# A change to a kernel

A Trainium2 kernel in Tile for eight cores. Each change is traced through the code before it is run; then its result is given, and at the end why.

## The inputs

From the reference program:

~~~python
kernel_name = 'mk_vit_tower_d1_tok_img1024_r4_e381e9'
~~~

The reference program's inputs, by name, type and shape, before any split over the cores:

~~~text
x: bfloat16 [64, 3, 96, 96]
L0_tok_W: bfloat16 [256, 768]
L0_tok_b: bfloat16 [256]
L0_tok_cls_token: bfloat16 [1, 1, 256]
L0_tok_pos_embedding: bfloat16 [1, 37, 256]
L0_attn_Wq: bfloat16 [256, 1024]
L0_attn_bq: bfloat16 [1024]
L0_attn_Wk: bfloat16 [256, 1024]
L0_attn_bk: bfloat16 [1024]
L0_attn_Wv: bfloat16 [256, 1024]
L0_attn_bv: bfloat16 [1024]
L0_attn_Wo: bfloat16 [1024, 256]
L0_attn_bo: bfloat16 [256]
L0_ffn_q_node_w: bfloat16 [15, 256]
L0_ffn_q_node_b: bfloat16 [15]
L0_ffn_q_w1: bfloat16 [16, 256, 64]
L0_ffn_q_b1: bfloat16 [16, 64]
L0_ffn_q_w2: bfloat16 [16, 64, 256]
L0_ffn_q_b2: bfloat16 [16, 256]
L0_ffn_k_node_w: bfloat16 [15, 256]
L0_ffn_k_node_b: bfloat16 [15]
L0_ffn_k_w1: bfloat16 [16, 256, 64]
L0_ffn_k_b1: bfloat16 [16, 64]
L0_ffn_k_w2: bfloat16 [16, 64, 256]
L0_ffn_k_b2: bfloat16 [16, 256]
L0_ffn_v_node_w: bfloat16 [15, 256]
L0_ffn_v_node_b: bfloat16 [15]
L0_ffn_v_w1: bfloat16 [16, 256, 64]
L0_ffn_v_b1: bfloat16 [16, 64]
L0_ffn_v_w2: bfloat16 [16, 64, 256]
L0_ffn_v_b2: bfloat16 [16, 256]
~~~

## The kernel

This version passes the check below.

~~~python
import concourse.bass as bass
import concourse.tile as tile
from concourse import mybir
from concourse.masks import make_identity
from concourse.kernels.custom_comms.mesh import tile_mesh_allgather_device
BF = mybir.dt.bfloat16
F32 = mybir.dt.float32
I32 = mybir.dt.int32
AF = mybir.ActivationFunctionType
OP = mybir.AluOpType
AX = mybir.AxisListType
CORES = ("core_a", "core_b", "hbm")
FFN = ("q", "k", "v")
EPS = 1e-5
MAGIC, K1, K2 = float(0x5F1FFFF9), 2.38924456, 0.703952253
def input_shard_spec():
    return {"x": (CORES, None, None, None)}
def kernel(tc, ins, outs):
    nc = tc.nc
    out = outs[0][:]
    ins = {k: v[:] for k, v in ins.items()}
    vec, act, pe, pool, sp = nc.vector, nc.scalar, nc.tensor, nc.gpsimd, nc.sync
    p = "L0_tok_", "L0_attn_", "L0_ffn_"
    W, Wb, cls, pos = (ins[p[0] + n] for n in ("W", "b", "cls_token", "pos_embedding"))
    A = {n: ins[p[1] + n] for n in ("Wq", "bq", "Wk", "bk", "Wv", "bv", "Wo", "bo")}
    Fi = {f: {n: ins[f"{p[2]}{f}_{n}"] for n in ("node_w", "node_b", "w1", "b1", "w2", "b2")} for f in FFN}
    with tc.sbuf_pool(name="const", bufs=1) as cp, tc.sbuf_pool(name="work", bufs=2) as wp, \
            tc.psum_pool(name="ps", bufs=8) as pp:
        def psum(shape, dt, name):
            return pp.tile(shape, dt, name=name, tag="ps")
        xs = [cp.tile([72, 1536], BF, name=f"xs{h}") for h in range(2)]
        Ws = cp.tile([128, 2, 768], BF, name="Ws")
        rows = cp.tile([18, 128], BF, name="rows")
        posr = cp.tile([128, 256], BF, name="posr")
        bb = cp.tile([128, 256], BF, name="bb")
        zx = cp.tile([128, 512], BF, name="zx")
        ident = cp.tile([128, 128], BF, name="ident")
        vec.memset(zx[:], 0.0)
        pool.memset(posr[:], 0.0)
        pool.memset(bb[:], 0.0)
        make_identity(nc, ident[:])
        for h in range(2):
            sp.dma_start(out=xs[h][:], in_=ins["x"][4 * h:4 * h + 4].rearrange("b c (hp ph) w -> (b c hp) (ph w)", ph=16))
        sp.dma_start(out=Ws[:], in_=W.rearrange("(t p) k -> p t k", p=128))
        dummy = cp.tile([128, 1], F32, name="dummy")
        vec.memset(dummy[:], 1.0)
        dummy2 = cp.tile([128, 1], F32, name="dummy2")
        act.activation(dummy2[:], dummy[:], AF.Exp)
        for i in range(2):
            act.dma_start(out=bb[64 * i + 1:64 * i + 37, :], in_=Wb.partition_broadcast(36))
            act.dma_start(out=bb[64 * i:64 * i + 1, :], in_=cls[0])
            sp.dma_start(out=posr[64 * i:64 * i + 37, :], in_=pos[0])
        ident32 = cp.tile([128, 128], F32, name="ident32")
        vec.tensor_copy(ident32[:], ident[:])
        ones = cp.tile([128, 32], F32, name="ones")
        vec.memset(ones[:], 1.0 / 256.0)
        bc = cp.tile([128, 128], F32, name="bc")
        vec.memset(bc[:], 0.5 * K2 / 32.0)
        gm = cp.tile([128, 4], F32, name="gm")
        vec.memset(gm[:], 0.0)
        for k in range(4):
            vec.memset(gm[32 * k:32 * k + 32, k:k + 1], 1.0)
        H = range(2)
        xT = [cp.tile([128, 2, 3, 4, 64], BF, name=f"xT{h}") for h in H]
        xhi = [cp.tile([128, 2, 8, 64], BF, name=f"xhi{l}") for l in range(2)]
        xlo = [cp.tile([128, 2, 8, 64], BF, name=f"xlo{l}") for l in range(2)]
        k32 = cp.tile([128, 8, 323], F32, name="k32")
        h2 = cp.tile([128, 2, 8, 64], F32, name="h2")
        hidv = [cp.tile([128, 8, 4, 64], BF, name=f"hidv{h}") for h in H]
        q2 = [cp.tile([128, 2, 175], BF, name=f"q2_{h}") for h in H]
        P = [cp.tile([128, 2, 128], BF, name=f"P{h}") for h in H]
        for h in H:
            vec.memset(xT[h][:], 0.0)
        def rowload(q, a, b, src):
            q.dma_start(out=rows[a:b, :], in_=src.rearrange("(t p) -> t p", p=128))
        Wt = {n: cp.tile([128, 2, 1024], BF, name=n) for n in ("Wq", "Wk", "Wv")}
        sp.dma_start(out=Wt["Wv"][:], in_=A["Wv"].rearrange("(c p) n -> p c n", p=128))
        bvb = cp.tile([128, 1024], BF, name="bvb")
        sp.dma_start(out=bvb[:], in_=A["bv"].partition_broadcast(128))
        for n in ("Wq", "Wk"):
            sp.dma_start(out=Wt[n][:], in_=A[n].rearrange("(c p) n -> p c n", p=128))
        posb = cp.tile([128, 256], F32, name="posb")
        pbh = cp.tile([128, 256], BF, name="pbh")
        pbl = cp.tile([128, 256], BF, name="pbl")
        pool.tensor_tensor(posb[:], posr[:], bb[:], OP.add)
        pool.tensor_copy(pbh[:], posb[:])
        pool.tensor_tensor(pbl[:], posb[:], pbh[:], OP.subtract)
        rowload(pool, 0, 8, A["bq"])
        rowload(pool, 8, 16, A["bk"])
        rowload(pool, 16, 18, A["bo"])
        pool.memset(k32[:, :, 296:323], 0.0)
        nws = cp.tile([45, 256], BF, name="nws")
        nbb = cp.tile([128, 45], BF, name="nbb")
        b1s = cp.tile([128, 3, 8], BF, name="b1s")
        b2x = cp.tile([128, 3, 256], BF, name="b2x")
        for i, f in enumerate(FFN):
            pool.dma_start(out=nws[15 * i:15 * i + 15, :], in_=Fi[f]["node_w"])
            pool.dma_start(out=nbb[:, 15 * i:15 * i + 15], in_=Fi[f]["node_b"].partition_broadcast(128))
        pool.memset(b2x[:], 0.0)
        for t in xhi[1:] + xlo[1:]:
            for c in range(2):
                pool.memset(t[:, c, :, 37:64], 0.0)
        for c in range(2):
            pool.memset(h2[:, c, :, 37:64], 0.0)
        for i, f in enumerate(FFN):
            pool.dma_start(out=b1s[:, i, :], in_=Fi[f]["b1"].rearrange("l h -> (l h)").rearrange("(p j) -> p j", j=8))
            pool.dma_start(out=b2x[0:128:8, i, :], in_=Fi[f]["b2"])
        for h in H:
            pool.memset(q2[h][:, :, 148:175], 0.0)
            pool.memset(P[h][:], 0.0)
            for j in range(8):
                pool.memset(hidv[h][:, j, :, 37:64], 0.0)
        Wo = cp.tile([128, 8, 256], BF, name="Wo")
        sp.dma_start(out=Wo[:], in_=A["Wo"].rearrange("(t p) n -> p t n", p=128))
        w1, w2 = {}, {}
        for f in FFN:
            w1[f] = cp.tile([128, 2, 1024], BF, name=f"w1{f}")
            for c in range(2):
                sp.dma_start(out=w1[f][:, c, :].rearrange("p (l h) -> p l h", l=16),
                             in_=Fi[f]["w1"][:, c * 128:(c + 1) * 128, :].rearrange("l p h -> p l h"))
            w2[f] = cp.tile([128, 8, 256], BF, name=f"w2{f}")
            sp.dma_start(out=w2[f][:], in_=Fi[f]["w2"].rearrange("l h o -> (l h) o").rearrange("(p j) o -> p j o", j=8))
        WT = cp.tile([128, 6, 256], BF, name="WT")
        rT = cp.tile([128, 18], F32, name="rT")
        hh = cp.tile([128, 2, 8, 37], F32, name="hh")
        def warm(n):
            d = psum([128, 512], F32, "warm")
            for _ in range(n):
                pe.matmul(d[:], lhsT=zx[:, 0:128], rhs=zx[:], start=True, stop=True)
        xp = [cp.tile([72, 2, 6, 8, 16], BF, name=f"xp{h}") for h in H]
        def relay(h):
            xv = xs[h][:].rearrange("p (ph w) -> p ph w", w=96)
            for hf in range(2):
                vec.tensor_copy(xp[h][:, hf], xv[:, hf * 8:(hf + 1) * 8, :].rearrange("p a (w b) -> p w a b", w=6))
        def xtrans(h):
            pt = psum([128, 2, 6, 72], BF, "pt")
            for hf in range(2):
                for w in range(6):
                    pe.transpose(pt[:, hf, w, :].rearrange("p (c b q) -> p b c q", c=3, b=4), xp[h][:, hf, w].rearrange("p a b -> p (a b)"), ident[0:72, 0:72])
            for hf in range(2):
                dst = xT[h][:, hf].rearrange("p c b n -> p (c b) n")[:, :, 1:37].rearrange("p x (q w) -> p x q w", w=6)
                (vec.tensor_copy, act.copy)[hf](dst, pt[:, hf].rearrange("p w (x q) -> p x q w", q=6))
        def wtrans():
            for t in range(2):
                wps = psum([128, 6, 128], BF, "wps")
                for k in range(6):
                    pe.transpose(wps[:, k, :], Ws[:, t, k * 128:(k + 1) * 128], ident[:])
                (act.copy, vec.tensor_copy)[t](WT[:, :, t * 128:(t + 1) * 128], wps[:])
        def embed(pr):
            h, q = divmod(pr, 2)
            ps = psum([128, 256], F32, "eps")
            for k in range(6):
                c, hf = divmod(k, 2)
                pe.matmul(ps[:], lhsT=xT[h][:, hf, c, 2 * q:2 * q + 2, :].rearrange("p b n -> p (b n)"), rhs=WT[:, k, :], start=k == 0, stop=False)
            pe.matmul(ps[:], lhsT=ident[:], rhs=pbh[:], start=False, stop=False)
            pe.matmul(ps[:], lhsT=ident[:], rhs=pbl[:], start=False, stop=True)
            return ps
        def ln1(h, es):
            st = wp.tile([128, 2, 6], F32, name="bst")
            mv = wp.tile([128, 2, 2], F32, name="mv")
            for q in range(2):
                vec.bn_stats(st[:, q], es[q][:])
                vec.bn_aggr(mv[:, q], st[:, q])
            v, y, t1, r = (wp.tile([128, 2], F32, name=f"l{n}") for n in "vytr")
            vec.tensor_scalar(v[:], mv[:, :, 1], EPS, None, OP.add)
            vec.tensor_scalar(y[:].bitcast(I32), v[:].bitcast(I32), -0.5, MAGIC, OP.mult, OP.add)
            vec.tensor_tensor(t1[:], y[:], y[:], OP.mult)
            vec.tensor_tensor(t1[:], t1[:], v[:], OP.mult)
            vec.scalar_tensor_tensor(y[:], t1[:], K1, y[:], OP.subtract, OP.mult)
            vec.scalar_tensor_tensor(t1[:], y[:], K2 * K2, y[:], OP.mult, OP.mult)
            vec.tensor_tensor(t1[:], t1[:], v[:], OP.mult)
            vec.tensor_scalar(y[:], y[:], 0.5 * K2, None, OP.mult)
            vec.scalar_tensor_tensor(r[:], t1[:], 3.0, y[:], OP.subtract, OP.mult)
            for q in range(2):
                xh = wp.tile([128, 256], F32, name="xh")
                vec.tensor_scalar(xh[:], es[q][:], mv[:, q, 0:1], r[:, q:q + 1], OP.subtract, OP.mult)
                tp = psum([128, 2, 128], F32, "xtp")
                for c in range(2):
                    pe.transpose(tp[:, c], xh[:, c * 128:(c + 1) * 128], ident32[:])
                d = slice(4 * h + 2 * q, 4 * h + 2 * q + 2)
                tv = tp[:].rearrange("p c (i n) -> p c i n", i=2)
                act.copy(xhi[0][:, :, d, :], tv)
                vec.tensor_tensor(xlo[0][:, :, d, :], tv, xhi[0][:, :, d, :], OP.subtract)
        hs = [wp.tile([128, 256], F32, name=f"hs{pr}", bufs=1) for pr in range(4)]
        def htrans(pr):
            tp = psum([128, 2, 128], F32, "htp")
            for c in range(2):
                pe.transpose(tp[:, c], hs[pr][:, c * 128:(c + 1) * 128], ident32[:])
            for c in range(2):
                act.activation(hh[:, c, 2 * pr:2 * pr + 2, :], tp[:, c].rearrange("p (i n) -> p i n", i=2)[:, :, 0:37], AF.Identity, bias=rT[:, 16 + c:17 + c])
        def smalls():
            rps = psum([128, 18], BF, "rps")
            pe.transpose(rps[:], rows[:], ident[0:18, 0:18])
            vec.tensor_copy(rT[:], rps[:])
        def ln_stats(src, g, l):
            n = 37 * g
            sq = wp.tile([128, 2, 4 * g, 37], F32, name=f"sq{g}", bufs=1)
            for t in range(2):
                act.activation(sq[:, t], src(t, 0, 4 * g), AF.Square)
            st = psum([128, 2, g, 37], F32, "st")
            for s in range(2):
                for t in range(2):
                    for k in range(4):
                        rhs = sq[:, t, k * g:(k + 1) * g] if s else src(t, k * g, (k + 1) * g)
                        pe.matmul(st[32 * k:32 * k + 32, s], lhsT=ones[:], rhs=rhs, start=t == 0, stop=t == 1, tile_position=(0, 32 * k))
            st = st[:].rearrange("p s g n -> p s (g n)")
            def tile_(name):
                return wp.tile([128, n], F32, name=f"{name}{g}")
            m, m2, v, y, t1 = tile_("m"), tile_("m2"), tile_("v"), tile_("y"), tile_("t1")
            vec.tensor_copy(m[:], st[:, 0])
            vec.tensor_tensor(m2[:], m[:], m[:], OP.mult)
            vec.scalar_tensor_tensor(v[:], st[:, 1], EPS, m2[:], OP.add, OP.subtract)
            vec.tensor_scalar(y[:].bitcast(I32), v[:].bitcast(I32), -0.5, MAGIC, OP.mult, OP.add)
            vec.tensor_tensor(t1[:], y[:], y[:], OP.mult)
            vec.tensor_tensor(t1[:], t1[:], v[:], OP.mult)
            vec.scalar_tensor_tensor(y[:], t1[:], K1, y[:], OP.subtract, OP.mult)
            vec.scalar_tensor_tensor(t1[:], y[:], K2 * K2, y[:], OP.mult, OP.mult)
            vec.tensor_tensor(t1[:], t1[:], v[:], OP.mult)
            yb = wp.tile([128, 4, n], F32, name=f"yb{g}")
            vec.tensor_tensor(yb[:], y[:].unsqueeze(1).to_broadcast([128, 4, n]), gm[:].unsqueeze(2).to_broadcast([128, 4, n]), OP.mult)
            R = wp.tile([128, 2, 4, n], F32, name=f"R{g}")
            vec.scalar_tensor_tensor(R[:, 0], t1[:].unsqueeze(1).to_broadcast([128, 4, n]), 3.0, yb[:], OP.subtract, OP.mult)
            vec.scalar_tensor_tensor(R[:, 1], m[:].unsqueeze(1).to_broadcast([128, 4, n]), -1.0, R[:, 0], OP.mult, OP.mult)
            return R
        def ln_apply(src, R, g, l, i0):
            bps = [psum([128, 4 * g, 37], F32, f"bps{s}") for s in range(2)]
            for s in range(2):
                pe.matmul(bps[s][:], lhsT=bc[:], rhs=R[:, s], start=True, stop=True)
            xa = wp.tile([128, 2, 4 * g, 37], F32, name=f"xa{g}", bufs=1)
            for t in range(2):
                vec.tensor_tensor(xa[:, t], src(t, 0, 4 * g), bps[0][:], OP.mult)
                vec.tensor_tensor(xa[:, t], xa[:, t], bps[1][:], OP.add)
                d = slice(i0, i0 + 4 * g)
                act.copy(xhi[l][:, t, d, 0:37], xa[:, t])
                vec.tensor_tensor(xlo[l][:, t, d, 0:37], xa[:, t], xhi[l][:, t, d, 0:37], OP.subtract)
        q32 = cp.tile([128, 8, 8, 37], F32, name="q32")
        def qk():
            for t in range(8):
                for nm in ("Wq", "Wk"):
                    ps = psum([128, 8, 37], F32, "qps")
                    n = 0
                    for c in range(2):
                        for xx in (xhi, xlo):
                            pe.matmul(ps[:], lhsT=Wt[nm][:, c, t * 128:(t + 1) * 128], rhs=xx[0][:, c, :, 0:37], start=n == 0, stop=n == 3)
                            n += 1
                    if nm == "Wq":
                        act.activation(q32[:, t], ps[:], AF.Identity, bias=rT[:, t:t + 1])
                    else:
                        vec.tensor_scalar(k32[:, t, 0:296], ps[:].rearrange("p i n -> p (i n)"), rT[:, 8 + t:9 + t], None, OP.add)
        v32 = [cp.tile([128, 1024], F32, name=f"v32_{pr}") for pr in range(4)]
        def vproj(pr):
            for g in range(2):
                ps = psum([128, 512], F32, "vps2")
                n = 0
                for c in range(2):
                    for xx in (xhi, xlo):
                        lt = xx[0][:, c, 2 * pr:2 * pr + 2, :].rearrange("p i n -> p (i n)")
                        pe.matmul(ps[:], lhsT=lt, rhs=Wt["Wv"][:, c, g * 512:(g + 1) * 512], start=n == 0, stop=n == 3)
                        n += 1
                vec.tensor_tensor(v32[pr][:, g * 512:(g + 1) * 512], ps[:], bvb[:, g * 512:(g + 1) * 512], OP.add)
        def scores(pr):
            ps = [psum([128, 8, 37], F32, f"sps{e}") for e in range(2)]
            for t in range(8):
                for i in range(2):
                    a = (2 * pr + i) * 37
                    for e in range(2):
                        r = slice(64 * e, 64 * e + 64)
                        pe.matmul(ps[e][64 * i:64 * i + 64, t, :], lhsT=k32[r, t, a:a + 64], rhs=q32[r, t, 2 * pr + i, :], start=True, stop=True)
            res = []
            for e in range(2):
                s = wp.tile([128, 8, 37], F32, name=f"s32_{e}")
                act.activation(s[:], ps[e][:], AF.Copy, scale=0.125)
                res.append(s)
            return res
        ohi = [cp.tile([128, 8, 4, 37], BF, name=f"ohi{h}") for h in H]
        olo = [cp.tile([128, 8, 4, 37], BF, name=f"olo{h}") for h in H]
        def attnv(pr, s32):
            ps = [psum([128, 8, 37], F32, f"ops{i}") for i in range(2)]
            for t in range(8):
                for i in range(2):
                    for e in range(2):
                        r = slice(64 * i, 64 * i + 37)
                        c0 = (2 * t + e) * 64
                        pe.matmul(ps[i][64 * e:64 * e + 64, t, :], lhsT=v32[pr][r, c0:c0 + 64], rhs=s32[e][r, t, :], start=True, stop=True)
            h, q = divmod(pr, 2)
            for i in range(2):
                act.copy(ohi[h][:, :, 2 * q + i, :], ps[i][:])
                vec.tensor_tensor(olo[h][:, :, 2 * q + i, :], ps[i][:], ohi[h][:, :, 2 * q + i, :], OP.subtract)
        def wo(h):
            for c in range(2):
                ps = psum([128, 4, 37], F32, "wops")
                n = 0
                for t in range(8):
                    for o in (ohi, olo):
                        pe.matmul(ps[:], lhsT=Wo[:, t, c * 128:(c + 1) * 128], rhs=o[h][:, t], start=n == 0, stop=n == 15)
                        n += 1
                vec.tensor_tensor(h2[:, c, 4 * h:4 * h + 4, 0:37], ps[:], hh[:, c, 4 * h:4 * h + 4], OP.add)
        nwT = cp.tile([128, 2, 45], BF, name="nwT")
        nnb = cp.tile([128, 45], F32, name="nnb")
        b1c = cp.tile([128, 3, 8], F32, name="b1c")
        def node_setup():
            nps = psum([128, 2, 46], BF, "nps")
            for c in range(2):
                pe.transpose(nps[:, c, 0:45], nws[:, c * 128:(c + 1) * 128], ident[0:45, 0:45])
            vec.tensor_copy(nwT[:], nps[:, :, 0:45])
            pool.tensor_scalar(nnb[:], nbb[:], -1.0, None, OP.mult)
            pool.tensor_copy(b1c[:], b1s[:])
        def bits(h):
            sps = psum([128, 2, 45], F32, "sp")
            for q in range(2):
                n = 0
                for c in range(2):
                    for xx in (xhi, xlo):
                        a = 4 * h + 2 * q
                        lt = xx[1][:, c, a:a + 2, :].rearrange("p i n -> p (i n)")
                        pe.matmul(sps[:, q, :], lhsT=lt, rhs=nwT[:, c, :], start=n == 0, stop=n == 3)
                        n += 1
            b = wp.tile([128, 6, 15], BF, name="bits")
            vec.tensor_tensor(b[:].rearrange("p (r f) n -> p r (f n)", f=3), sps[:], nnb[:].unsqueeze(1).to_broadcast([128, 2, 45]), OP.is_ge)
            prev = wp.tile([128, 6, 2], BF, name="t1")
            vec.tensor_copy(prev[:, :, 1], b[:, :, 0])
            vec.tensor_scalar(prev[:, :, 0], b[:, :, 0], -1.0, 1.0, OP.mult, OP.add)
            for lv in (1, 2):
                n = 2 ** lv
                cur = wp.tile([128, 6, n, 2], BF, name=f"t{lv + 1}")
                vec.tensor_tensor(cur[:, :, :, 1], prev[:], b[:, :, n - 1:2 * n - 1], OP.mult)
                vec.tensor_tensor(cur[:, :, :, 0], prev[:], cur[:, :, :, 1], OP.subtract)
                prev = cur[:].rearrange("p g n t -> p g (n t)")
            sr = wp.tile([128, 6, 8, 2, 8], BF, name="sr")
            pb = prev.unsqueeze(3).to_broadcast([128, 6, 8, 8])
            vec.tensor_tensor(sr[:, :, :, 1, :], pb, b[:, :, 7:15].unsqueeze(3).to_broadcast([128, 6, 8, 8]), OP.mult)
            vec.tensor_tensor(sr[:, :, :, 0, :], pb, sr[:, :, :, 1, :], OP.subtract)
            return sr
        M = [cp.tile([128, 3, 4, 64], BF, name=f"M{h}") for h in H]
        def mask(h, sr):
            for q in range(2):
                mp = psum([128, 3, 128], BF, "mp")
                for f in range(3):
                    pe.transpose(mp[:, f, :], sr[:, 3 * q + f].rearrange("p a b c -> p (a b c)"), ident[:])
                act.copy(M[h][:, :, 2 * q:2 * q + 2, :].rearrange("p f i n -> p f (i n)"), mp[:])
        k2 = [cp.tile([128, 2, 4, 37], BF, name=f"k2_{h}") for h in H]
        v2 = [cp.tile([128, 256], BF, name=f"v2_{pr}") for pr in range(4)]
        def up(h, i):
            f = FFN[i]
            if f == "v":
                hid = hidv[h][:, :, :, 0:37]
            else:
                hid = wp.tile([128, 8, 4, 37], BF, name="hid")[:]
            rl = wp.tile([128, 8, 4, 37], BF, name="rl")
            w1v = w1[f][:].rearrange("p c (q j) -> p c q j", j=8)
            for j in range(8):
                ps = psum([128, 4, 37], F32, "hps")
                for c in range(2):
                    pe.matmul(ps[:], lhsT=w1v[:, c, :, j], rhs=xhi[1][:, c, 4 * h:4 * h + 4, 0:37], start=c == 0, stop=c == 1)
                if j % 4 == 2:
                    vec.tensor_scalar(rl[:, j], ps[:], b1c[:, i, j:j + 1], 0.0, OP.add, OP.max)
                else:
                    act.activation(rl[:, j], ps[:], AF.Relu, bias=b1c[:, i, j:j + 1])
            return hid, rl
        def domask(h, i, hr):
            hid, rl = hr
            for j in range(8):
                vec.tensor_tensor(hid[:, j], rl[:, j], M[h][:, i, :, 0:37], OP.mult)
        def down(h, i, hr):
            f = FFN[i]
            hid = hr[0]
            if f != "v":
                for c in range(2):
                    ps = psum([128, 4, 37], F32, "ups")
                    pe.matmul(ps[:], lhsT=b2x[:, i, c * 128:(c + 1) * 128], rhs=M[h][:, i, :, 0:37], start=True, stop=False)
                    for j in range(8):
                        pe.matmul(ps[:], lhsT=w2[f][:, j, c * 128:(c + 1) * 128], rhs=hid[:, j], start=False, stop=j == 7)
                    act.copy(q2[h][:, c, 0:148] if f == "q" else k2[h][:, c].rearrange("p i n -> p (i n)"), ps[:].rearrange("p i n -> p (i n)"))
            else:
                for q in range(2):
                    s2 = slice(2 * q, 2 * q + 2)
                    ps = psum([128, 256], F32, "u2ps")
                    pe.matmul(ps[:], lhsT=M[h][:, i, s2, :].rearrange("p i n -> p (i n)"), rhs=b2x[:, i, :], start=True, stop=False)
                    for j in range(8):
                        pe.matmul(ps[:], lhsT=hidv[h][:, j, s2, :].rearrange("p i n -> p (i n)"), rhs=w2[f][:, j, :], start=False, stop=j == 7)
                    (act.copy if q == 0 else vec.tensor_copy)(v2[2 * h + q][:], ps[:])
        ht = [cp.tile([128, 2, 256], F32, name=f"ht{h}") for h in H]
        def h2trans(h):
            for q in range(2):
                a = 4 * h + 2 * q
                tp = psum([128, 256], F32, "tp")
                for c in range(2):
                    pe.transpose(tp[:, c * 128:(c + 1) * 128], h2[:, c, a:a + 2, :].rearrange("p i n -> p (i n)"), ident32[:])
                act.copy(ht[h][:, q], tp[:])
        def softmax(h):
            ps = psum([128, 2, 37], F32, "s2ps")
            for q in range(2):
                for i in range(2):
                    a = (2 * q + i) * 37
                    for c in range(2):
                        pe.matmul(ps[64 * i:64 * i + 64, q, :], lhsT=q2[h][:, c, a:a + 64], rhs=k2[h][:, c, 2 * q + i, :], start=c == 0, stop=c == 1)
            mx = wp.tile([128, 2], F32, name="mx")
            vec.tensor_reduce(mx[:], ps[:], AX.X, OP.max)
            sh = wp.tile([128, 2, 37], F32, name="sh")
            vec.tensor_tensor(sh[:], ps[:], mx[:].unsqueeze(2).to_broadcast([128, 2, 37]), OP.subtract)
            for i in range(2):
                r = slice(64 * i, 64 * i + 64)
                act.activation(P[h][r, :, 64 * i:64 * i + 37], sh[r], AF.Exp, scale=1.0 / 16.0)
            ri = wp.tile([128, 2], F32, name="ri")
            vec.tensor_reduce(ri[:], P[h][:], AX.X, OP.add)
            vec.reciprocal(ri[:], ri[:])
            return ri
        def ptrans(h):
            PT = wp.tile([128, 2, 128], BF, name="PT")
            tp = psum([128, 2, 128], BF, "ptp")
            for q in range(2):
                pe.transpose(tp[:, q], P[h][:, q, :], ident[:])
            vec.tensor_copy(PT[:], tp[:])
            return PT
        ov = out.rearrange("(r hf pr i) n d -> hf pr i n r d", r=8, hf=2, pr=2)
        def final(h, PT, ri, q):
            mine = cp.tile([128, 256], BF, name=f"mine{h}{q}")
            op = psum([128, 256], F32, "fps")
            pe.matmul(op[:], lhsT=PT[:, q], rhs=v2[2 * h + q][:], start=True, stop=True)
            vec.scalar_tensor_tensor(mine[:], op[:], ri[:, q:q + 1], ht[h][:, q], OP.mult, OP.add)
            every = cp.tile([128, 8, 256], BF, name=f"every{h}{q}")
            tile_mesh_allgather_device(tc, every[:], mine[:], "R P F -> S P R F", replica_groups=[list(range(8))])
            for i in range(2):
                sp.dma_start(out=ov[h, q, i], in_=every[64 * i:64 * i + 37])
        srcA = lambda t, a, b: h2[:, t, a:b, 0:37]
        srcB = lambda t, a, b: h2[:, t, 4 + a:4 + b, 0:37]
        warm(6)
        relay(0)
        relay(1)
        xtrans(0)
        warm(1)
        wtrans()
        es = [embed(0), embed(1)]
        ln1(0, es)
        for pr in range(2):
            act.copy(hs[pr][:], es[pr][:])
        xtrans(1)
        es = [embed(2), embed(3)]
        vproj(0)
        ln1(1, es)
        for pr in range(2):
            act.copy(hs[2 + pr][:], es[pr][:])
        vproj(1)
        smalls()
        qk()
        for pr in range(4):
            htrans(pr)
        node_setup()
        s0 = scores(0)
        s1 = scores(1)
        vproj(2)
        attnv(0, s0)
        attnv(1, s1)
        vproj(3)
        s2 = scores(2)
        wo(0)
        s3 = scores(3)
        RA = ln_stats(srcA, 1, 1)
        attnv(2, s2)
        attnv(3, s3)
        ln_apply(srcA, RA, 1, 1, 0)
        wo(1)
        h2trans(0)
        srA = bits(0)
        hq = up(0, 0)
        RB = ln_stats(srcB, 1, 1)
        mask(0, srA)
        domask(0, 0, hq)
        hk = up(0, 1)
        ln_apply(srcB, RB, 1, 1, 4)
        domask(0, 1, hk)
        down(0, 0, hq)
        srB = bits(1)
        down(0, 1, hk)
        hv = up(0, 2)
        mask(1, srB)
        domask(0, 2, hv)
        h2trans(1)
        riA = softmax(0)
        hq = up(1, 0)
        domask(1, 0, hq)
        down(0, 2, hv)
        PT = ptrans(0)
        hk = up(1, 1)
        domask(1, 1, hk)
        down(1, 0, hq)
        final(0, PT, riA, 0)
        final(0, PT, riA, 1)
        down(1, 1, hk)
        hv = up(1, 2)
        domask(1, 2, hv)
        riB = softmax(1)
        PT = ptrans(1)
        down(1, 2, hv)
        final(1, PT, riB, 0)
        final(1, PT, riB, 1)
~~~

## The check

Each version is built for the chip and then run in the instruction-level simulator with its race detector on. The run must end, and the outputs must be finite and agree with the reference within bounds. A version can fail by a data race, a semaphore race, a deadlock, NaN or inf, wrong values, a read of memory that it has not written, or a refusal by the build. The simulator fills memory that was never written with NaN and refuses most reads of bytes that still belong to an earlier tile. Tile gives a tile its slot at its first write; tiles of one tag take their slots in the order in which the code first writes them, while other ready work may be reordered; a deadlock over slots is found when the kernel is built. The race detector takes semaphore waits and drains, with what follows from them, as order. Queue order serves between TensorE's matmuls and transposes, except in the row-tile case below; on another engine it does not order a compute instruction's write after an earlier compute instruction's read, whatever the distance. It also counts as data races, when nothing orders them, two engines on one PSUM bank and 32-partition quadrant, reads included; two matmuls from different row tiles of one tiling mode into one bank and quadrant; and two Pool instructions in which different Q7 cores both read or both write the same 16 partitions, the cores being counted from each operand's start partition. A wait on an engine's compute instruction covers its earlier compute instructions. Most reads of SBUF or PSUM bytes last written under another tensor's name are refused, padding included.

## Change 1, to the kernel above

~~~diff
--- before.py
+++ after.py
@@ -35,21 +35,21 @@
         bb = cp.tile([128, 256], BF, name="bb")
         zx = cp.tile([128, 512], BF, name="zx")
         ident = cp.tile([128, 128], BF, name="ident")
+        vec.memset(bb[:], 0.0)
+        vec.memset(posr[:], 0.0)
         vec.memset(zx[:], 0.0)
-        pool.memset(posr[:], 0.0)
-        pool.memset(bb[:], 0.0)
         make_identity(nc, ident[:])
         for h in range(2):
             sp.dma_start(out=xs[h][:], in_=ins["x"][4 * h:4 * h + 4].rearrange("b c (hp ph) w -> (b c hp) (ph w)", ph=16))
         sp.dma_start(out=Ws[:], in_=W.rearrange("(t p) k -> p t k", p=128))
+        for i in range(2):
+            act.dma_start(out=bb[64 * i + 1:64 * i + 37, :], in_=Wb.partition_broadcast(36))
+            act.dma_start(out=bb[64 * i:64 * i + 1, :], in_=cls[0])
+            pool.dma_start(out=posr[64 * i:64 * i + 37, :], in_=pos[0])
         dummy = cp.tile([128, 1], F32, name="dummy")
         vec.memset(dummy[:], 1.0)
         dummy2 = cp.tile([128, 1], F32, name="dummy2")
         act.activation(dummy2[:], dummy[:], AF.Exp)
-        for i in range(2):
-            act.dma_start(out=bb[64 * i + 1:64 * i + 37, :], in_=Wb.partition_broadcast(36))
-            act.dma_start(out=bb[64 * i:64 * i + 1, :], in_=cls[0])
-            sp.dma_start(out=posr[64 * i:64 * i + 37, :], in_=pos[0])
         ident32 = cp.tile([128, 128], F32, name="ident32")
         vec.tensor_copy(ident32[:], ident[:])
         ones = cp.tile([128, 32], F32, name="ones")
@@ -79,12 +79,6 @@
         sp.dma_start(out=bvb[:], in_=A["bv"].partition_broadcast(128))
         for n in ("Wq", "Wk"):
             sp.dma_start(out=Wt[n][:], in_=A[n].rearrange("(c p) n -> p c n", p=128))
-        posb = cp.tile([128, 256], F32, name="posb")
-        pbh = cp.tile([128, 256], BF, name="pbh")
-        pbl = cp.tile([128, 256], BF, name="pbl")
-        pool.tensor_tensor(posb[:], posr[:], bb[:], OP.add)
-        pool.tensor_copy(pbh[:], posb[:])
-        pool.tensor_tensor(pbl[:], posb[:], pbh[:], OP.subtract)
         rowload(pool, 0, 8, A["bq"])
         rowload(pool, 8, 16, A["bk"])
         rowload(pool, 16, 18, A["bo"])
@@ -152,16 +146,16 @@
             for k in range(6):
                 c, hf = divmod(k, 2)
                 pe.matmul(ps[:], lhsT=xT[h][:, hf, c, 2 * q:2 * q + 2, :].rearrange("p b n -> p (b n)"), rhs=WT[:, k, :], start=k == 0, stop=False)
-            pe.matmul(ps[:], lhsT=ident[:], rhs=pbh[:], start=False, stop=False)
-            pe.matmul(ps[:], lhsT=ident[:], rhs=pbl[:], start=False, stop=True)
+            pe.matmul(ps[:], lhsT=ident[:], rhs=posr[:], start=False, stop=False)
+            pe.matmul(ps[:], lhsT=ident[:], rhs=bb[:], start=False, stop=True)
             return ps
-        def ln1(h, es):
+        def ln1(es):
             st = wp.tile([128, 2, 6], F32, name="bst")
             mv = wp.tile([128, 2, 2], F32, name="mv")
             for q in range(2):
                 vec.bn_stats(st[:, q], es[q][:])
                 vec.bn_aggr(mv[:, q], st[:, q])
-            v, y, t1, r = (wp.tile([128, 2], F32, name=f"l{n}") for n in "vytr")
+            v, y, t1, r, nm = (wp.tile([128, 2], F32, name=f"l{n}") for n in "vytrn")
             vec.tensor_scalar(v[:], mv[:, :, 1], EPS, None, OP.add)
             vec.tensor_scalar(y[:].bitcast(I32), v[:].bitcast(I32), -0.5, MAGIC, OP.mult, OP.add)
             vec.tensor_tensor(t1[:], y[:], y[:], OP.mult)
@@ -171,16 +165,21 @@
             vec.tensor_tensor(t1[:], t1[:], v[:], OP.mult)
             vec.tensor_scalar(y[:], y[:], 0.5 * K2, None, OP.mult)
             vec.scalar_tensor_tensor(r[:], t1[:], 3.0, y[:], OP.subtract, OP.mult)
-            for q in range(2):
-                xh = wp.tile([128, 256], F32, name="xh")
-                vec.tensor_scalar(xh[:], es[q][:], mv[:, q, 0:1], r[:, q:q + 1], OP.subtract, OP.mult)
-                tp = psum([128, 2, 128], F32, "xtp")
-                for c in range(2):
-                    pe.transpose(tp[:, c], xh[:, c * 128:(c + 1) * 128], ident32[:])
-                d = slice(4 * h + 2 * q, 4 * h + 2 * q + 2)
-                tv = tp[:].rearrange("p c (i n) -> p c i n", i=2)
-                act.copy(xhi[0][:, :, d, :], tv)
-                vec.tensor_tensor(xlo[0][:, :, d, :], tv, xhi[0][:, :, d, :], OP.subtract)
+            vec.scalar_tensor_tensor(nm[:], mv[:, :, 0], -1.0, r[:], OP.mult, OP.mult)
+            res = []
+            for q in range(2):
+                xh = wp.tile([128, 256], F32, name=f"xh{q}")
+                act.activation(xh[:], es[q][:], AF.Identity, bias=nm[:, q:q + 1], scale=r[:, q:q + 1])
+                res.append(xh)
+            return res
+        def ln1b(pr, xh):
+            tp = psum([128, 2, 128], F32, "xtp")
+            for c in range(2):
+                pe.transpose(tp[:, c], xh[:, c * 128:(c + 1) * 128], ident32[:])
+            tv = tp[:].rearrange("p c (i n) -> p c i n", i=2)
+            d = slice(2 * pr, 2 * pr + 2)
+            act.copy(xhi[0][:, :, d, :], tv)
+            vec.tensor_tensor(xlo[0][:, :, d, :], tv, xhi[0][:, :, d, :], OP.subtract)
         hs = [wp.tile([128, 256], F32, name=f"hs{pr}", bufs=1) for pr in range(4)]
         def htrans(pr):
             tp = psum([128, 2, 128], F32, "htp")
@@ -265,7 +264,7 @@
                     a = (2 * pr + i) * 37
                     for e in range(2):
                         r = slice(64 * e, 64 * e + 64)
-                        pe.matmul(ps[e][64 * i:64 * i + 64, t, :], lhsT=k32[r, t, a:a + 64], rhs=q32[r, t, 2 * pr + i, :], start=True, stop=True)
+                        pe.matmul(ps[e][64 * i:64 * i + 37, t, :], lhsT=k32[r, t, a:a + 37], rhs=q32[r, t, 2 * pr + i, :], start=True, stop=True)
             res = []
             for e in range(2):
                 s = wp.tile([128, 8, 37], F32, name=f"s32_{e}")
@@ -428,19 +427,21 @@
         relay(0)
         relay(1)
         xtrans(0)
-        warm(1)
         wtrans()
-        es = [embed(0), embed(1)]
-        ln1(0, es)
+        xtrans(1)
+        es = [embed(pr) for pr in range(4)]
+        xh = ln1(es[:2])
+        for pr in range(2):
+            ln1b(pr, xh[pr])
+        xh = ln1(es[2:])
+        vproj(0)
         for pr in range(2):
             act.copy(hs[pr][:], es[pr][:])
-        xtrans(1)
-        es = [embed(2), embed(3)]
-        vproj(0)
-        ln1(1, es)
         for pr in range(2):
-            act.copy(hs[2 + pr][:], es[pr][:])
+            ln1b(2 + pr, xh[pr])
         vproj(1)
+        for pr in range(2, 4):
+            act.copy(hs[pr][:], es[pr][:])
         smalls()
         qk()
         for pr in range(4):
~~~

### Trace

1. The hunks, in diff order.
- Head: the memsets of `posr` and `bb` move from pool to vec, ahead of the `zx` memset. The bias DMAs move before `dummy`, and the `posr` load moves from sp to pool.
- `posb`, `pbh`, `pbl` and their three pool instructions are removed.
- `embed`: the last two matmuls read `posr` and `bb` directly.
- `ln1`: drops `h`, adds `nm` (tag `ln`), builds `xh0`/`xh1` on act, and moves the transposes to `ln1b(pr, xh)`.
- `scores`: stationary width goes from 64 to 37, output partitions from `64*i:64*i+64` to `64*i:64*i+37`.
- Main order: `warm(1)` is dropped, four embeds run first, then ln1, ln1b, vproj and the hs copies in a new order.

2. Head. `vec.memset(bb[:], 0.0)` writes all 128 rows. The DMAs then write rows 1..36, 0, 65..100 and 64. `posr` gets rows 0..36 and 64..100. The remaining rows, 37..63 and 101..127, hold zero. Tile orders each DMA after the memset through write-after-write tracking. `pool.dma_start` of bf16 to bf16 is an ordinary copy. Both tiles are written before `embed` reads them, so this closes.

3. `embed` operands. `posr` and `bb` are [128,256] BF, the same shape and dtype as `pbh`. The sum posr + bb accumulates in fp32 through the identity, where before it was hi + lo of the fp32 sum. Both are exact to about fp32, so values are equal or better. Nothing else reads `posb`, `pbh` or `pbl`: a search of the printed code shows only the old `embed`. Closed.

4. `ln1` tags. The generator over "vytrn" makes names `lv`, `ly`, `lt`, `lr`, `ln`, two buffers each. `nm` = (mean * -1) * r, so xh = r*es - mean*r equals (es - mean)*r. In r, `(t1 - 3) * y` is formed; is the sign changed by this? The old code multiplied by the same `r`, so the sign is carried the same way. The first Newton step gives y' = (t1 - K1)*y, negative, and the second gives (t1 - 3)*y', positive. Good.

5. The activation: `act.activation(xh, es, AF.Identity, bias=nm[:, q:q+1], scale=r[:, q:q+1])`. The Trainium skill's ScalarE page allows scale and bias as [128,1] per-partition pointers, and both are fp32 here. Input is PSUM fp32, output SBUF fp32. Legal. Cancellation: mean*r is small against the values unless the mean dominates; the fma has one rounding, so error stays near fp32.
`scalar_tensor_tensor(nm, mv[:, :, 0], -1.0, r, OP.mult, OP.mult)` takes a strided [128,2] view and a [128,2] tile, both SBUF from partition 0. Legal.

6. PSUM slots: tag `ps`, 8 buffers, one bank each. First-write order: warm (1), pt0 (2), wps0 (3), wps1 (4), pt1 (5), eps0..3 (6,7,8,9), xtp0 (10), xtp1 (11), vproj(0) two (12,13), xtp2 (14), xtp3 (15), vproj(1) two (16,17), then rps.
eps3 as ninth needs one release, such as warm's: its only users are matmuls, so it frees. xtp0 as tenth needs a second, such as pt0's slot, freed after the xT copies. Numbers 11 to 13 take the slots of wps0, wps1 and pt1, which free without needing anything later.
xtp2 (14) needs a sixth release beyond these: either eps0's release or xtp0's. xtp0 is freed by its act copy and vec subtract, both before 14 in code. eps0 is freed after `act.copy(hs[0])`, also before the second ln1b in code. xtp3 and vproj(1) take xtp1's, eps0's, eps1's or vproj(0)'s.
eps2 and eps3 are held until `act.copy(hs[2])` and `hs[3]` after vproj(1). Those copies need the embeds. Can vproj(1) or anything before wait on them? With eps2 and eps3 held, six slots remain and each turns over without them. No cycle. smalls and qk follow the copies.

7. `xh` tiles: `xh0`, `xh1`, two buffers each, one use per ln1 call, so two uses in all. Tag growth is one [128,256] fp32 name with two buffers, 2 KiB per partition; removed are posb (1 KiB), pbh and pbl (512 B each), 2 KiB. `ln` adds a small padded tile: 2 buffers of [128,2] fp32, at most 256 B under 128-byte padding. Is the total near the limit? Large tiles: xs 6 KiB, Ws 3, bvb 2, Wt 12, Wo 4, w1 12, w2 12, WT 3, k32 10.1, q32 9.25, v32 16, xT 6, xhi/xlo 8, h2 4, hidv 8, mine 2, every 16, ht 4, xp 6, P/q2 about 1.7, ohi/olo 9.25, ident and the like about 4, b2x 1.5, M 3, k2/v2 about 3.2, hh 2.3: near 170. Work: hs 4, xh 4, s32 4.6, sq and xa 2.3, hid and rl 9.25, R, yb and the rest of the LN tiles about 7.5, sr 3, smaller ones about 2: about 37. Together near 207, so the limit is close.

8. Correcting step 7 with bytes for the change only. Old `xh` 2×1024 = 2048 and new 4096: +2048. `ln` +256 at most. posb −1024, pbh −512, pbl −512: −2048. Net is +256 at most, if padding is to 32 or 128 bytes.
The sum recounted in bytes, const: xs 6144, Ws 3072, rows 256, posr/bb 1024, zx 1024, ident 256, ident32 512, ones 128, bc 512, gm/dummies about 96, xT 6144, xhi+xlo 8192, k32 10336, h2 4096, hidv 8192, q2 1400, P 1024, Wt 12288, bvb 2048, nws 512, nbb 90, b1s 48, b2x 1536, Wo 4096, w1 12288, w2 12288, WT 3072, rT 72, hh 2368, xp 6144, q32 9472, v32 16384, ohi+olo 9472, nwT 180, nnb 180, b1c 96, M 3072, k2 1184, v2 2048, ht 4096, mine 2048, every 16384: about 173.9 thousand.
Work: hs 4096, xh 4096, sq 1184, xa 1184, s32 4736, hid+rl 9472, five LN tiles 1480, yb 1184, R 2368, sr 3072, t2/t3/t1/bits about 700, PT 1024, small about 800: about 35.4 thousand. Total is about 209.3 thousand against about 208 KiB. Roughly 3.6 thousand bytes remain before padding; the net 256 moves it little. The allgather's own buffers are unseen.

9. `scores`. Before, rows 37..63 and 101..127 of `ps[e]` were written with a junk-tolerant 64-wide stationary. Now each matmul writes partitions 0..36 and 64..100 only. Next line: `act.activation(s[:], ps[e][:], AF.Copy, scale=0.125)` reads all 128 partitions. Who writes rows 37..63 and 101..127 of this tile? In `scores`, only the matmul writes `ps[e]`; its output slice is 37 wide. No memset of it exists.
Does a matmul with 37 columns fill the quadrant? The Trainium skill's PSUM page says the inactive partitions of a written quadrant have the bit set but the data untouched. So those rows keep whatever the slot held under an earlier tile's name, such as `qps` or `htp`.

10. Does the downstream consumer excuse it? `attnv` reads `s32[e][r]` with r = 64*i..64*i+36, so the junk would be unused. The read itself still covers the unwritten rows. The check states that most reads of bytes last written under another tensor's name are refused, padding included. The slot has been used by many earlier tiles, 17 and more allocations over 8 slots, so the bytes belong to an earlier tile.

11. Remaining: `softmax` keeps its 64-wide output; `k32` columns beyond 296 are no longer read but remain written. `ln1b` with pr 0..3 covers xhi slots 0..7, and vproj(0) reads slots 0..1 after ln1b(0). Rows 37..63 of each embed pair: xT column zero plus zero bias give finite zeros with r from EPS. Closed.

12. The fault met for certain is the full-tile activation read in `scores(0)`, over partitions 37..63 and 101..127 that only earlier tiles wrote. Space is tight but nearly unchanged, and slots do not cycle. The forecast is a refused read of stale memory.

Verdict before the run: it reads memory that it has not written, or goes out of bounds (chance of passing: 4 in 100).

### Result

The version read memory that it had not written, or went out of bounds.

~~~text
concourse.bass_interp.WorkerFailure: Worker process crashed during simulation: 1 (exit code 1), 2 (exit code 1), 3 (exit code 1), 4 (exit code 1), 5 (exit code 1), 6 (exit code 1), 7 (exit code 1), 8 (exit code 1)
Worker 1 raised RuntimeError: Attempt to read data for psum tensor sps0_578 (id: 40) accessed memory that's potentially conflicting with
- qps_534 (line 30, id: 32)
(The other workers' errors are in this exception's `raised`, and on stderr.)
~~~

## Trying a fix

Steps 9 and 10 found this fault. The refused read of `sps0_578` (id 40) is the 128-partition `AF.Copy` in `scores`; `qps_534` (line 30, id 32) is the earlier tile whose bytes remain in the slot. The repair limits that copy to the two written 37-partition ranges, all that `attnv` uses.

~~~diff
--- before.py
+++ after.py
@@ -269,5 +269,7 @@
             for e in range(2):
                 s = wp.tile([128, 8, 37], F32, name=f"s32_{e}")
-                act.activation(s[:], ps[e][:], AF.Copy, scale=0.125)
+                for i in range(2):
+                    r = slice(64 * i, 64 * i + 37)
+                    act.activation(s[r], ps[e][r], AF.Copy, scale=0.125)
                 res.append(s)
             return res
~~~

Each copy now reads only partitions 0..36 or 64..100, written by the narrowed matmuls, and `attnv` reads exactly these rows of `s32`. No tile is added, so slots and space stay the same; two scores tiles now take four activations per call. Both start partitions are already used by other instructions. The remaining risk is a race or a wrong value that the early stop hid, perhaps in the reordered embedding or in `ln1`. Chance of passing: 88 in 100.

The patched version passed the check.

The run confirms that the refused read is gone and that neither a race nor a wrong value lay behind it; the patched version was not run on a chip. The patch cures the fault, because the stale partitions are no longer read, and it keeps the 37-wide matmuls. It gives up one activation per scores tile for two. Restoring the 64-wide stationary in `scores` would also mend it, at the cost of that hunk.

## Why change 1 failed

The rule that decides is the check's: most reads of bytes last written under another tensor's name are refused. In the passing kernel the 64-wide stationary `k32[r, t, a:a + 64]` protected the full-tile copy, since it wrote partitions 0..63 and 64..127. Only the checker objects: the stale rows would land in `s` and never be consumed.

The trace in hindsight. The forecast was right; steps 9 and 10 decided it. Step 6's count holds: with 8 slots the fourteenth first write needs a sixth release (14 − 8), one beyond the five it had listed. Two estimates in step 7 are false: "P/q2 about 1.7" should be about 2.4 KiB (1024 + 1400 bytes), and "R, yb and the rest of the LN tiles about 7.5" should be about 4.9 KiB (2368 + 1184 + 1480 bytes). Step 7's "Together near 207" was replaced by step 8's bytes. The space doubt is settled: the build finished, and the patched version passed.

To carry over. When a matmul's output is narrowed to fewer partitions of a PSUM tile, check that every later read of that tile, here the full-tile `act.activation`, covers only partitions written under that tile's name. Either narrow the read or have something else write the remaining partitions first.
